# A change to a kernel

A Trainium2 kernel in raw Bass. Each change is traced through the code before it is run; then its result is given, and at the end why.

## The inputs

From the reference program:

~~~python
kernel_name = 'mk_adaln_d1_jaxref_r8_3bbc98'
_drawn_inputs = setup_inputs
def setup_inputs(seed: int=0):
    np.random.seed(seed)
    _w = jnp.asarray
    def _L0_attn_setup():
        import jax, jax.numpy as jnp
        import numpy as np
        EPS = 1e-06
        key = jax.random.key(seed)
        ks = jax.random.split(key, 8)
        b, n, d, h = (2, 256, 128, 16)
        std = 0.02
        x = jax.random.normal(ks[0], (b, n, d), jnp.float32)
        Wq = jax.random.normal(ks[1], (d, d), jnp.float32) * std
        Wk = jax.random.normal(ks[2], (d, d), jnp.float32) * std
        Wv = jax.random.normal(ks[3], (d, d), jnp.float32) * std
        Wo = jax.random.normal(ks[4], (d, d), jnp.float32) * std
        Wbet = jax.random.normal(ks[5], (d, h), jnp.float32) * std
        Wf = jax.random.normal(ks[6], (d, h), jnp.float32) * std
        norm_w = jnp.ones((d,), jnp.float32)
        return {'x': x, 'Wq': Wq, 'Wk': Wk, 'Wv': Wv, 'Wo': Wo, 'Wbet': Wbet, 'Wf': Wf, 'norm_w': norm_w}
    _L0_attn_in = _L0_attn_setup()
    def _L0_ffn_setup():
        import jax, jax.numpy as jnp
        import numpy as np
        B, S, DIM, FFN, E = (4, 256, 128, 512, 8)
        key = jax.random.key(seed)
        k0, k1, k2, k3 = jax.random.split(key, 4)
        scale = 0.02
        return {'hidden_states': jax.random.normal(k0, (B, S, DIM), jnp.float32), 'router_w': jax.random.normal(k1, (DIM, E), jnp.float32) * scale, 'router_b': jnp.zeros((E,), jnp.float32), 'w1': jax.random.normal(k2, (E, DIM, 2 * FFN), jnp.float32) * scale, 'w2': jax.random.normal(k3, (E, FFN, DIM), jnp.float32) * scale}
    _L0_ffn_in = _L0_ffn_setup()
    _L0_c = _w((lambda *s: np.random.randn(*s).astype(np.float32) * 0.05)(16, 128))
    _L0_wmod = _w((lambda *s: np.random.randn(*s).astype(np.float32) * 0.05)(128, 6 * 128) * 128 ** (-0.5))
    _d = {'L0_attn_x': _L0_attn_in['x'], 'L0_attn_Wq': _L0_attn_in['Wq'], 'L0_attn_Wk': _L0_attn_in['Wk'], 'L0_attn_Wv': _L0_attn_in['Wv'], 'L0_attn_Wo': _L0_attn_in['Wo'], 'L0_attn_Wbet': _L0_attn_in['Wbet'], 'L0_attn_Wf': _L0_attn_in['Wf'], 'L0_attn_norm_w': _L0_attn_in['norm_w'], 'L0_ffn_router_w': _L0_ffn_in['router_w'], 'L0_ffn_router_b': _L0_ffn_in['router_b'], 'L0_ffn_w1': _L0_ffn_in['w1'], 'L0_ffn_w2': _L0_ffn_in['w2'], 'L0_c': _L0_c, 'L0_wmod': _L0_wmod}
    _x0 = _d['L0_attn_x']
    _d['L0_attn_x'] = jax.random.normal(jax.random.fold_in(jax.random.key(seed), 1), (16, 256, 128), dtype=_x0.dtype)
    del _x0
    return _d
def setup_inputs(seed=0):
    import zlib
    import numpy as np
    out = dict(_drawn_inputs(seed))
    spreads = {'L0_attn_norm_w': (1.0, 0.6), 'L0_ffn_router_b': (0.0, 0.8)}
    factors = {'L0_attn_Wbet': 8.0,
     'L0_attn_Wf': 8.0,
     'L0_ffn_router_w': 8.0,
     'L0_ffn_w1': 8.0,
     'L0_ffn_w2': 8.0}
    for name, (base, spread) in spreads.items():
        noise = np.random.default_rng([zlib.crc32(name.encode()), seed]).standard_normal(out[name].shape)
        drawn = base * np.exp(spread * noise) if base else spread * noise
        out[name] = jnp.asarray(drawn.astype(out[name].dtype))
    for name, factor in factors.items():
        out[name] = (out[name] * factor).astype(out[name].dtype)
    return out
~~~

## The kernel

This version passes the check below. Parts that the changes do not touch are left out, as marked.

~~~python
from contextlib import ExitStack
import concourse.bass as bass
from concourse import mybir
F32 = mybir.dt.float32
I32 = mybir.dt.int32
U32 = mybir.dt.uint32
ALU = mybir.AluOpType
ACT = mybir.ActivationFunctionType
AX_X = mybir.AxisListType.X
P = 128
LN_EPS = 1e-5
K_EPS = 1e-12
O_EPS = 1e-6
def adaln_block(nc, x, Wq, Wk, Wv, Wo, Wbet, Wf, norm_w, router_w, router_b, w1, w2, c, wmod, out):
    B, N, D = x.shape
    H = Wbet.shape[1]
    HD = D // H
    E, _, F2 = w1.shape
    FF = F2 // 2
    FC = FF // P
    NHALF = 2
    HB = B // NHALF
    NTIME = N // P
    assert HB * H == P and N == 2 * P and D == P
    NT = HB * N // P
    PC = 4
    CT = NT // PC
    C = 4
    NCH = N // C
    GC = 4
    NG = NCH // GC
    SR = 16
    UR = 4
    NS = HD + C
    XR = 7
    YR = 8
    PG = NG - 1
    AT_SQUARES = (NG // 2 + 1) * GC + GC - 1
    AT_SUMS, AT_ROOTS, AT_ATTEND, AT_STATS, AT_ROWS = AT_SQUARES + 2, AT_SQUARES + 4, 50, 51, 55
    F_ATTEND, F_ROOT, F_TURN, F_GATES = 3, 8, 9, 15
    MOVE = 4
    SCAT = F_TURN + 3
    YIN = 12
    NF = NT + E - 1
    NFE = NF * P
    D1 = D + 1
    sorted_h = [nc.dram_tensor(f"sorted_h{s}", (NFE, D1), F32, kind="Internal").ap() for s in range(NTIME)]
    placed_y = [nc.dram_tensor(f"placed_y{s}", (NT * P + NFE, D), F32, kind="Internal").ap() for s in range(NTIME)]
    x_t = x.rearrange("b (s p) d -> p (b s) d", p=P)
    out_t = out.rearrange("b (s p) d -> s p b d", p=P)
    with ExitStack() as ctx:
        def sb(name, shape, dt=F32):
            return ctx.enter_context(nc.sbuf_tensor(name, shape, dt))
        sems = {}
        def sem(name, h=None):
            key = name if h is None else f"{name}{h}"
            if key not in sems:
                sems[key] = ctx.enter_context(nc.semaphore(key))
            return sems[key]
        X = sb("X", [P, B * N // P, D])
        XNB = sb("XN", [P, NT, D])
        big = sb("big", [P, 12288])
        RAW = big[:, 0:6144].rearrange("p (d x t) -> p d x t", d=HD, x=3)
        TMP = big[:, 6144:9216]
        QKV = big[:, 9216:12288].rearrange("p (r b x t) -> p r b x t", r=2, b=2, x=3)
# ... lines 66 to 68 left out
        HT = ph[:, 0:1024].rearrange("p (r t) -> p r t", r=2)
        BFT = ph[:, 1024:2048].rearrange("p (r b t) -> p r b t", r=2, b=2)
        WOG = ph[:, :].rearrange("p (b d) -> p b d", b=B)
        WP = sb("WP", [P, 3, D])
        WBF = sb("WBF", [P, H, 2])
        WBFR = sb("WBFR", [P, 2, H])
        WO = sb("WO", [P, D])
        NW = sb("NW", [P, 1])
        RW = sb("RW", [P, E])
        RB = sb("RB", [P, E])
        CT_ = sb("CT_", [P, B])
        MOD = sb("MOD", [P, 4, B])
        GATE = sb("GATE", [B, 2, D])
        ID = sb("ID", [P, P])
        LOWER = sb("LOWER", [P, P])
        ONES = sb("ONES", [P, P])
        prod_o = sb("prod_o", [P, 2, NS, GC * C * HD])
        K_ = [sb(f"K{h}", [P, N, HD]) for h in range(NHALF)]
        Q_ = [sb(f"Q{h}", [P, N, HD]) for h in range(NHALF)]
        X_ = [sb(f"X{h}", [P, N, 2 * HD]) for h in range(NHALF)]
        PD = [sb(f"PD{h}", [P, C, N]) for h in range(NHALF)]
        GAM = [sb(f"GAM{h}", [P, NCH]) for h in range(NHALF)]
        S_ = [sb(f"S{h}", [P, SR, HD, HD]) for h in range(NHALF)]
        p1 = [sb(f"p1{h}", [P, UR, C, HD, HD + 1]) for h in range(NHALF)]
        p2 = [sb(f"p2{h}", [P, HD, HD, C + 1]) for h in range(NHALF)]
        sm = sb("sm", [P, 8, N])
        st = sb("st", [P, NT, 6])
        mv = sb("mv", [P, NT, 2])
        ve = sb("ve", [P, NT])
        sd = sb("sd", [P, NT])
# ... lines 99 to 121 left out
        maxp = [sb(f"maxp{h}", [P, NT]) for h in range(NHALF)]
        tex = [sb(f"tex{h}", [P, NF], I32) for h in range(NHALF)]
        pos = [sb(f"pos{h}", [P, NT], U32) for h in range(NHALF)]
        bank = [ctx.enter_context(nc.psum_tensor(f"bank{i}", [P, 512], F32)) for i in range(8)]
        ATT_BANKS = [[bank[i] for i in (4, 5, 0, 1)], [bank[i] for i in (4, 5, 4, 5)]]
        TURN_BANKS = [[bank[i] for i in (0, 1, 0, 1)], [bank[4]] * 4]
        BACK_BANKS = [[bank[i] for i in (2, 3, 2, 3)], [bank[5]] * 4]
        block = ctx.enter_context(nc.Block())
        k1 = K_[1][:, :, :].rearrange("p t d -> p (t d)")
        WM = k1[:, 0:6 * D].rearrange("p (j f) -> p j f", j=6)
        CROW = k1[0:B, 6 * D:7 * D]
        CE = k1[0:B, 7 * D:8 * D]
        GTMP = k1[0:B, 8 * D:10 * D].rearrange("p (j d) -> p j d", j=2)
        po1 = prod_o[:, 1, :, :].rearrange("p a b -> p (a b)")
        L = po1[:, 0:NCH * C * C].rearrange("p (n a) -> p n a", n=NCH)
        BA = po1[:, NCH * C * C:NCH * C * C + 2 * N].rearrange("p (x t) -> p x t", x=2)
        OT = [X_[h][:, 0:P // 2, :].rearrange("p t d -> p (t d)").rearrange("p (b t) -> p b t", b=HB) for h in range(NHALF)]
        flatx = [X_[h][:, :, :].rearrange("p t d -> p (t d)") for h in range(NHALF)]
        H2 = [[flatx[h][:, HB * P + s * HB * D1:HB * P + (s + 1) * HB * D1].rearrange("p (n d) -> p n d", d=D1)
               for h in range(NHALF)] for s in range(NTIME)]
        YG = [[K_[h][:, s * P:(s + 1) * P, :].rearrange("p t d -> p (t d)").rearrange("p (n d) -> p n d", n=HB)
               for h in range(NHALF)] for s in range(NTIME)]
        OV = [[Q_[h][:, s * P:(s + 1) * P, :].rearrange("p t d -> p (t d)").rearrange("p (v t) -> p v t", v=HD)
               for h in range(NHALF)] for s in range(NTIME)]
        XG = [X[:, :, :].rearrange("p (b s) d -> p s b d", s=NTIME)[:, s, :, :] for s in range(NTIME)]
        XN1 = X_[1][:, 0:P, :].rearrange("p t d -> p (t d)").rearrange("p (n d) -> p n d", n=NT)
        XN = [XNB[:, :, :], XN1]
        SM = [sm, XNB[:, :, :].rearrange("p n d -> p (n d)").rearrange("p (x t) -> p x t", x=8)]
        SQO = [[XNB[:, h * HB:(h + 1) * HB, :].rearrange("p n d -> p (n d)").rearrange("p (t v) -> p t v", v=HD) for h in range(NHALF)],
               [flatx[h][:, HB * P + HB * D1:2 * HB * P + HB * D1].rearrange("p (t v) -> p t v", v=HD) for h in range(NHALF)]]
        flatq = [Q_[h][:, :, :].rearrange("p t d -> p (t d)") for h in range(NHALF)]
        XS = flatq[0][:, 0:XR * D1].rearrange("p (r d) -> p r d", r=XR)
        XST = flatq[1][:, 0:2 * P].rearrange("p (r d) -> p r d", r=2)
        YS = flatq[1][:, 2 * P:2 * P + YR * D].rearrange("p (r d) -> p r d", r=YR)
        GU, GUT = (S_[h][:, :, :, :].rearrange("p n v k -> p (n v k)").rearrange("p (r f) -> p r f", r=2) for h in range(NHALF))
        GB = WOG
        QK = prod_o[:, 0, :, :].rearrange("p a b -> p (a b)")
        PADS = TMP[:, 0:NF * D1].rearrange("p (n d) -> p n d", n=NF)
        H2T = K_[0][:, 0:P, :].rearrange("p t d -> p (t d)").rearrange("p (r t) -> p r t", r=2)
        def scale_outputs(engine, s):
            rn = sm[:, 4, :]
            for h in range(NHALF):
                engine.wait_ge(sem("prod_ready", h), (s + 1) * NG // 2)
                engine.tensor_tensor(OV[s][h], K_[h][:, s * P:(s + 1) * P, :].rearrange("p t v -> p v t"),
                                     rn[:, h * P:(h + 1) * P].unsqueeze(1).broadcast_to([P, HD, P]), ALU.mult)\
                    .then_inc(sem(f"ov_ready{h}_", s), 1)
        def move_outputs(queue, s):
            for h in range(NHALF):
                queue.wait_ge(sem(f"ov_ready{h}_", s), 1)
                if s == 0:
                    queue.wait_ge(sem("prod_ready", h), NG // 2)
                else:
                    queue.wait_ge(sem("att_ps", 0), 4)
                for b in range(HB):
                    queue.dma_start(OT[h][:, b, :], OV[s][h][b * H:(b + 1) * H, :, :]).then_inc(sem(f"ot_in{h}_", s), 16)
        def make_products(engine, g, h):
            k = g * NHALF + h
            if k >= 2:
                engine.wait_ge(sem("o_ps"), k - 1)
            elif k == 0:
                for hh in range(NHALF):
                    engine.wait_ge(sem("prep_done", hh), 1)
            slot = prod_o[:, k % 2, :, :].rearrange("p s (n i v) -> p s n i v", n=GC, i=C)
            for m in range(GC):
                n = g * GC + m
                engine.wait_ge(sem("s_ready", h), n + 1)
                q = Q_[h][:, n * C:(n + 1) * C, :].rearrange("p i k -> p k i").unsqueeze(3).broadcast_to([P, HD, C, HD])
                s_ = S_[h][:, n % SR, :, :].rearrange("p v k -> p k v").unsqueeze(2).broadcast_to([P, HD, C, HD])
                engine.tensor_tensor(slot[:, 0:HD, m, :, :], q, s_, ALU.mult)
            engine.wait_ge(sem("u_ready", h), (g + 1) * GC)
            u = X_[h][:, :, 0:HD].rearrange("p (n i) v -> p n i v", i=C)[:, g * GC:(g + 1) * GC, :, :]
            for d in range(C):
                w = PD[h][:, d, :].rearrange("p (n i) -> p n i", i=C)[:, g * GC:(g + 1) * GC, d:C]
                last = engine.tensor_tensor(slot[:, HD + d, :, d:C, :], w.unsqueeze(3).broadcast_to([P, GC, C - d, HD]),
                                            u[:, :, 0:C - d, :], ALU.mult)
            last.then_inc(sem("prod_ready", h), 1)
        def load_y(queue, s, q):
            if q == 0:
                for g in range((s + 1) * NF - YR, (s + 1) * NF):
                    queue.wait_ge(sem(f"ys_out{g % YR}"), 16 * (g // YR + 1))
            rows = placed_y[s][4 * q * P:4 * (q + 1) * P, :].rearrange("(n p) d -> p n d", p=P)
            queue.dma_start(YG[s][q // 2][:, q % 2 * 4:q % 2 * 4 + 4, :], rows).then_inc(sem(f"y_in{q}"), 16)
        def store_out(queue, s, q):
            queue.wait_ge(sem("out_ready", s), q + 1)
            queue.dma_start(out_t[s][:, 4 * q:4 * q + 4, :], XG[s][:, 4 * q:4 * q + 4, :]).then_inc(sem("stored"), 16)
        def shifted(queue, k):
            queue.wait_ge(sem("shifted"), 4 * (k + 1))
        def over(v):
            return v.unsqueeze(2).broadcast_to([P, N, HD])
        @block.sync
        def _(sp):
# ... lines 213 to 224 left out
            sp.dma_start(RW[:, :], router_w).then_inc(sem("wo_in"), 16)
            sp.dma_start(RB[:, :], router_b.rearrange("(a e) -> a e", a=1).broadcast_to([P, E])).then_inc(sem("wo_in"), 16)
            sp.wait_ge(sem("const_set"), 1)
            for s in range(NTIME):
# ... lines 229 to 266 left out
        def _(pe):
# ... lines 268 to 278 left out
            def turn_rows(k):
                h, pc = divmod(k, PC)
                pe.wait_ge(sem("xn_ready", h), CT * (pc + 1))
                if k >= 2:
                    pe.wait_ge(sem("ht_evac"), 2 * (k - 1))
                elif k == 0:
                    pe.wait_ge(sem("ct_ready"), 1)
                for i in range(CT):
                    m = pe.transpose(bank[(0, 7)[k % 2]][:, i * P:(i + 1) * P], XN[h][:, pc * CT + i, :], ID[:, :])
                m.then_inc(sem("xnt_ps"), 1)
# ... lines 289 to 342 left out
            def turn_rows2(k):
                s, q = divmod(k, 4)
                pe.wait_ge(sem("xn2_ready", s), 4 * (q + 1))
                if s == 0 and q >= 2:
                    shifted(pe, k - 2)
                elif s == 1 and q >= 1:
                    pe.wait_ge(sem("lg_part"), q)
                for i in range(4):
                    m = pe.transpose(TURN_BANKS[s][q][:, i * P:(i + 1) * P], XNB[:, 4 * q + i, :], ID[:, :])
                m.then_inc(sem("xn2t_ps"), 1)
            def router(k):
                s, q = divmod(k, 4)
                shifted(pe, k)
                for i in range(4):
                    t = i if s else 4 * q + i
                    m = pe.matmul(bank[4 if s else 5][:, t * E:(t + 1) * E], H2T[:, k % 2, i * P:(i + 1) * P], RW[:, :], start=True, stop=True)
                m.then_inc(sem("lg_ps", s), 1)
                if k == 4:
                    pe.wait_ge(sem("x1_ready", 1), 4)
                elif k >= 2:
                    pe.wait_ge(sem("h2_evac"), k if s else k - 1)
                for i in range(4):
                    m = pe.transpose(BACK_BANKS[s][q][:, i * P:(i + 1) * P], H2T[:, k % 2, i * P:(i + 1) * P], ID[:, :])
                m.then_inc(sem("h2_ps"), 1)
            def gate_rows(q):
                if q == 0:
                    pe.wait_ge(sem("h2_evac"), 8)
                else:
                    pe.wait_ge(sem("gb_evac"), q)
                for i in range(4):
                    b = 4 * q + i
                    m = pe.matmul(bank[5][:, i * P:(i + 1) * P], ID[0:B, b:b + 1].broadcast_to([B, P]), GATE[:, 1, :], start=True, stop=True)
                m.then_inc(sem("gb_ps"), 1)
            def rank(s):
                pe.wait_ge(sem("oh_ready", s), 1)
                ohf = oh[:, :, :].rearrange("p t e -> p (t e)")
                pe.matmul(bank[4][:, 0:NT * E], LOWER[:, :], ohf, start=True, stop=True)
                pe.matmul(bank[4][:, NT * E:2 * NT * E], ONES[:, :], ohf, start=True, stop=True).then_inc(sem("rank_ps", s), 1)
            for g in range(NG):
                if g == AT_ATTEND // GC - 1:
                    pe.wait_ge(sem("wog_ready"), B)
                    for q in range(4):
                        attend(0, q)
                if g == AT_ROWS // GC:
                    turn_rows2(0)
                    for q in range(4):
# ... lines 389 to 391 left out
                for h in range(NHALF):
                    sum_outputs(g, h)
                    if g == AT_ROWS // GC and h == 0:
                        rank(0)
            pe.wait_ge(sem("w1_in"), 16)
            pe.wait_ge(sem("w2_in"), 16)
            pe.wait_ge(sem("h2_evac"), 4)
            pe.wait_ge(sem("o_evac"), NG * NHALF)
            G = NTIME * NF
            expert = {}
            def turn_x(g):
                pe.wait_ge(sem(f"xs_in{g % XR}"), 16 * (g // XR + 1))
                if g >= 1:
                    pe.wait_ge(sem("xst_ready"), g)
                if g >= 4:
                    pe.wait_ge(sem("ys_ready"), g - 3)
                pe.transpose(bank[0][:, 0:P], XS[:, g % XR, 0:D], ID[:, :]).then_inc(sem("xt_ps"), 1)
            def hidden(g):
# ... lines 410 to 414 left out
                for k in range(2):
                    if g >= 2:
                        pe.wait_ge(sem("silu_a") if k == 0 else sem("gu_ready"), g - 1)
                    pe.matmul(bank[(1, 6)[g % 2] + k][:, :], XST[:, g % 2, :],
                              W1[:, bass.ds(expert[g], 1), k * FF:(k + 1) * FF],
# ... lines 420 to 422 left out
            def turn_g(g):
                pe.wait_ge(sem("gu_ready"), g + 1)
                if g >= 1:
                    pe.wait_ge(sem("gut_ready"), g)
                for k in range(FC):
                    m = pe.transpose(bank[3][:, k * P:(k + 1) * P], GU[:, g % 2, k * P:(k + 1) * P], ID[:, :])
                m.then_inc(sem("gut_ps"), 1)
            def second(g):
                pe.wait_ge(sem("gut_ready"), g + 1)
                if g >= 1:
                    pe.wait_ge(sem("ys_ready"), g)
                pe.wait_ge(sem("xst_ready"), min(g + 4, G))
                for k in range(FC):
                    m = pe.matmul(bank[0][:, P:P + D], GUT[:, g % 2, k * P:(k + 1) * P], W2[:, bass.ds(expert[g], 1), k, :],
                                  start=(k == 0), stop=(k == FC - 1))
                m.then_inc(sem("y_ps"), 1)
# ... lines 439 to 458 left out
        def _(pool):
            done = [0]
            def link(ins):
                done[0] += 1
                ins.then_inc(sem("pool_link"), 1)
                pool.wait_ge(sem("pool_link"), done[0])
# ... lines 465 to 480 left out
            for h in range(NHALF):
# ... lines 482 to 487 left out
                pool.wait_ge(sem("decays_ready", h), 1)
                pool.tensor_tensor(X_[h][:, :, HD:2 * HD], K_[h][:, :, :], over(w), ALU.mult).then_inc(sem("uw_started", h), 1)
                pool.wait_ge(sem("uw_started", h), 2)
                pool.wait_ge(sem("q_raw", h), 1)
# ... lines 492 to 505 left out
                pool.wait_ge(sem("kk_done", h), 1)
                pool.tensor_tensor(K_[h][:, :, :], K_[h][:, :, :], over(ce), ALU.mult).then_inc(sem("k_decayed", h), 1)
                pool.tensor_tensor(Q_[h][:, :, :], Q_[h][:, :, :], over(cs), ALU.mult).then_inc(sem("q_decayed", h), 1)
            pool.wait_ge(sem("q_decayed", 0), 1)
# ... lines 510 to 516 left out
            def sort_row(s, t):
                pool.indirect_dma_start(sorted_h[s], bass.IndirectOffsetOnAxis(ap=pos[s][:, t:t + 1], axis=0),
                                        H2[s][t // HB][:, t % HB, :], None).then_inc(sem("scattered", s), 16)
            for s in range(NTIME):
                for h in range(NHALF):
                    if s == 0:
                        pool.wait_ge(sem("prod_ready", h), NG // 2 + 1)
                    else:
                        pool.wait_ge(sem("sqo_used"), 2)
# ... lines 526 to 528 left out
                if s == 0:
                    pool.wait_ge(sem("pos_ready", 0), 1)
                    pool.wait_ge(sem("h2_evac"), 4)
                    for t in range(NT):
                        sort_row(0, t)
            for g in range(NTIME * NF):
# ... lines 535 to 538 left out
                if g == SCAT:
                    pool.wait_ge(sem("pos_ready", 1), 1)
                    pool.wait_ge(sem("h2_evac"), 8)
                    for t in range(NT):
                        sort_row(1, t)
        @block.scalar
        def _(act):
            act.wait_ge(sem("c_in"), 16)
            act.activation(CE[:, :], CROW[:, :], ACT.Silu).then_inc(sem("ce_ready"), 1)
            act.wait_ge(sem("ct_ps"), 1)
            act.activation(CT_[:, :], bank[0][:, 0:B], ACT.Copy).then_inc(sem("ct_ready"), 1)
            act.wait_ge(sem("mod_ps"), 1)
            m4 = bank[1][:, 0:4 * B].rearrange("p (j b) -> p j b", j=4)
            act.activation(MOD[:, :, :], m4, ACT.Copy).then_inc(sem("mod_ready"), 1)
            act.wait_ge(sem("mod_ready"), 1)
            for j in (1, 3):
                act.activation(MOD[:, j, :], MOD[:, j, :], ACT.Identity, bias=1.0).then_inc(sem("mod_ready"), 1)
            roots = [0]
            def root(dst, src):
                roots[0] += 1
                act.wait_ge(sem("root_in"), roots[0])
                act.activation(dst, src, ACT.Sqrt).then_inc(sem("root_out"), 1)
            def modulate(dst, src, k, h, pc, j, done):
                for b2 in range(2):
                    b = h * HB + 2 * pc + b2
                    act.activation(dst[:, k % 2, b2 * N:(b2 + 1) * N], src[:, b2 * N:(b2 + 1) * N], ACT.Identity,
                                   scale=MOD[:, j + 1, b:b + 1], bias=MOD[:, j, b:b + 1]).then_inc(done, 1)
            def shift(k):
                h, pc = divmod(k, PC)
                if k == 0:
                    act.wait_ge(sem("mod_ready"), 3)
                act.wait_ge(sem("xnt_ps"), k + 1)
                if k >= 2:
                    act.wait_ge(sem("proj_ps"), 4 * (k - 1))
                modulate(HT, bank[(0, 7)[k % 2]], k, h, pc, 0, sem("ht_evac"))
# ... lines 574 to 586 left out
            def prepare(h):
                for r in range(2):
                    act.wait_ge(sem(f"raw_in{r}_", h), 64 * PC // 2)
                act.activation(K_[h][:, :, :], RAW[:, :, 1, :].rearrange("p d t -> p t d"), ACT.Square).then_inc(sem("ksq"), 1)
                act.activation(Q_[h][:, :, :], RAW[:, :, 0, :].rearrange("p d t -> p t d"), ACT.Copy).then_inc(sem("q_raw", h), 1)
                act.activation(SM[h][:, 0:2, :], BA[:, :, :], ACT.Sigmoid).then_inc(sem("ba_ready"), 1)
                act.wait_ge(sem("ba_ready"), h + 1)
                act.activation(SM[h][:, 0, :], SM[h][:, 0, :], ACT.Copy, scale=2.0).then_inc(sem("beta_ready", h), 1)
                root(SM[h][:, 3, :], SM[h][:, 2, :])
            root(sd[:, :], ve[:, :])
# ... lines 597 to 602 left out
                    prepare(0)
            prepare(1)
            def ubar(h, n):
                if n >= UR:
                    act.wait_ge(sem("u_ready", h), n - UR + 2)
                act.activation(p1[h][:, n % UR:n % UR + 2, :, :, HD],
                               X_[h][:, n * C:(n + 2) * C, 0:HD].rearrange("p (n i) v -> p n i v", n=2), ACT.Copy)\
                    .then_inc(sem("ubar_in", h), 1)
            def decay(h, n):
                act.wait_ge(sem("s_ready", h), n + 1)
                act.activation(p2[h][:, :, :, C], S_[h][:, n % SR, :, :], ACT.Copy, scale=GAM[h][:, n:n + 1])\
                    .then_inc(sem("decayed", h), 1)
            def out_group(g, h):
                k = g * NHALF + h
                act.wait_ge(sem("o_ps"), k + 1)
                act.wait_ge(sem("s_ready", h), min((g + 1) * GC + 1, NCH))
                act.activation(K_[h][:, g * GC * C:(g + 1) * GC * C, :],
                               bank[6 + k % 2][:, 0:GC * C * HD].rearrange("p (t v) -> p t v", v=HD), ACT.Copy)\
                    .then_inc(sem("o_evac"), 1)
            def squares(s):
                act.wait_ge(sem("o_evac"), (s + 1) * NG // 2 * NHALF)
                if s == 1:
                    for h in range(NHALF):
                        act.wait_ge(sem("prod_ready", h), NG)
                for h in range(NHALF):
                    act.activation(SQO[s][h], K_[h][:, s * P:(s + 1) * P, :], ACT.Square).then_inc(sem("sqo"), 1)
            for h in range(NHALF):
                act.wait_ge(sem("prep_done", h), 1)
                ubar(h, 0)
                ubar(h, 2)
            def rows(k):
                s, q = divmod(k, 4)
                act.wait_ge(sem("h2_ps"), k + 1)
                if k == 4:
                    act.wait_ge(sem("sqo_used"), 2)
                act.activation(H2[s][q // 2][:, q % 2 * 4:q % 2 * 4 + 4, 0:D], BACK_BANKS[s][q][:, :].rearrange("p (n d) -> p n d", n=4), ACT.Copy)\
                    .then_inc(sem("h2_evac"), 1)
            LAGG = 2
            for n in range(NCH):
                if n % 2 == 0 and n >= 2 and n + 2 < NCH:
                    for h in range(NHALF):
                        ubar(h, n + 2)
                for h in range(NHALF):
                    if n < NCH - 1:
                        decay(h, n)
                if n % GC == GC - 1 and n // GC >= LAGG:
                    for h in range(NHALF):
                        out_group(n // GC - LAGG, h)
                if n == AT_SQUARES:
                    squares(0)
                if n == AT_SUMS + 1:
                    root(sm[:, 3, :], sm[:, 2, :])
# ... lines 655 to 658 left out
            def exponentials(s):
                act.wait_ge(sem("lsub"), s + 1)
                act.activation(ex[:, :, :], ex[:, :, :], ACT.Exp).then_inc(sem("lexp"), 1)
            def gate_evac(q):
                act.wait_ge(sem("gb_ps"), q + 1)
                act.activation(GB[:, 4 * q:4 * q + 4, :], bank[5][:, :].rearrange("p (n d) -> p n d", n=4), ACT.Copy)\
                    .then_inc(sem("gb_evac"), 1)
            for g in range(NG - LAGG, NG):
                for h in range(NHALF):
                    out_group(g, h)
# ... lines 669 to 671 left out
            G = NTIME * NF
            def silu(g):
                act.wait_ge(sem("h_ps"), 2 * g + 1)
                if g >= 2:
                    act.wait_ge(sem("gut_ps"), g - 1)
                act.activation(GU[:, g % 2, :], bank[(1, 6)[g % 2]][:, :], ACT.Silu).then_inc(sem("silu_a"), 1)
            def gut(g):
                act.wait_ge(sem("gut_ps"), g + 1)
                if g >= 2:
                    act.wait_ge(sem("y_ps"), g - 1)
                act.activation(GUT[:, g % 2, :], bank[3][:, :], ACT.Copy).then_inc(sem("gut_ready"), 1)
            for g in range(G + 1):
                if g < G:
# ... lines 685 to 696 left out
        def _(dve):
            done = [0]
            def link(ins):
                done[0] += 1
                ins.then_inc(sem("dve_link"), 1)
                dve.wait_ge(sem("dve_link"), done[0])
            roots = [0]
            def ask_root(var, t):
                roots[0] += 1
                dve.tensor_copy(t, var).then_inc(sem("root_in"), 1)
                dve.wait_ge(sem("root_in"), roots[0])
            def rsqrt(var, sroot, y, t):
                dve.wait_ge(sem("root_out"), roots[0])
                link(dve.reciprocal(y, sroot))
                link(dve.tensor_tensor(t, y, y, ALU.mult))
                link(dve.tensor_tensor(t, t, var, ALU.mult))
                link(dve.tensor_scalar(t, t, -0.5, 1.5, ALU.mult, ALU.add))
                dve.tensor_tensor(y, y, t, ALU.mult).then_inc(sem("roots_ready"), 1)
                dve.wait_ge(sem("roots_ready"), roots[0])
            def stats(tile, ready, tiles):
                for t in tiles:
                    T = tile(t)
                    if ready == "xn_ready" and T % 4 == 0:
                        dve.wait_ge(sem(f"x_in{T // 4}"), 16)
                    last = dve.bn_stats(st[:, t, :], X[:, T, :])
                link(last)
            def variances():
                for t in range(NT):
                    last = dve.bn_aggr(mv[:, t, :], st[:, t, :])
                link(last)
                link(dve.tensor_scalar(ve[:, :], mv[:, :, 1], LN_EPS, None, ALU.add))
                ask_root(ve[:, :], y2[:, :])
            def scale(h, tile, XN, ready, tiles):
                if ready == "xn2_ready" and h == 1:
                    dve.wait_ge(sem("xn2t_ps"), 4)
                for t in tiles:
                    dve.tensor_scalar(XN[:, t, :], X[:, tile(t), :], mv[:, t, 0:1], yy[:, t:t + 1], ALU.subtract, ALU.mult)\
                        .then_inc(sem(ready, h), 1)
            def normalise(h):
                def tile(t):
                    return h * NT + t
                stats(tile, "xn_ready", range(NT))
                variances()
                rsqrt(ve[:, :], sd[:, :], yy[:, :], y2[:, :])
                scale(h, tile, XN[h], "xn_ready", range(NT))
# ... lines 742 to 753 left out
            def prepare(h):
                K, XX = K_[h], X_[h]
# ... lines 756 to 758 left out
                def at(v, i, j=None):
                    return v.rearrange("p (n i) -> p n i", i=C)[:, :, i:(j or i + 1)]
# ... lines 761 to 779 left out
                link(dve.scalar_tensor_tensor(out=rn, in0=beta, scalar=-1.0, in1=cs, op0=ALU.mult, op1=ALU.mult))
                dve.tensor_copy(GAM[h][:, :].unsqueeze(2), at(cs, C - 1)).then_inc(sem("decays_ready", h), 1)
                dve.wait_ge(sem("decays_ready", h), 1)
                Lf = L[:, :, :]
# ... lines 784 to 803 left out
                for j in range(C - 1):
# ... lines 805 to 810 left out
                    if j < C - 2:
                        link(ins)
                    else:
                        ins.then_inc(sem("prep_done", h), 1)
                        dve.wait_ge(sem("prep_done", h), 1)
# ... lines 816 to 826 left out
                                         in1=WO[:, :], op0=ALU.mult, op1=ALU.mult).then_inc(sem("wog_ready"), 1)
            prepare(1)
            for h in range(NHALF):
                dve.memset(S_[h][:, 0, :, :], 0.0).then_inc(sem("s_ready", h), 1)
            def from_state(h, n):
                dve.wait_ge(sem("s_ready", h), n + 1)
                s_ = S_[h][:, n % SR, :, :].unsqueeze(1).broadcast_to([P, C, HD, HD])
                w = X_[h][:, n * C:(n + 1) * C, HD:2 * HD].unsqueeze(2).broadcast_to([P, C, HD, HD])
                dve.tensor_tensor(p1[h][:, n % UR, :, :, 0:HD], s_, w, ALU.mult).then_inc(sem("seq_w", h), 1)
            def sum_u(h, n):
                dve.wait_ge(sem("seq_w", h), n + 1)
                dve.wait_ge(sem("ubar_in", h), n // 2 + 1)
                dve.tensor_reduce(X_[h][:, n * C:(n + 1) * C, 0:HD], p1[h][:, n % UR, :, :, :], AX_X, ALU.add)\
                    .then_inc(sem("u_ready", h), 1)
            def outer(h, n):
                if n == 0:
                    dve.wait_ge(sem("k_decayed", h), 1)
                dve.wait_ge(sem("u_ready", h), n + 1)
                u = X_[h][:, n * C:(n + 1) * C, 0:HD].rearrange("p i v -> p v i").unsqueeze(2).broadcast_to([P, HD, HD, C])
                k = K_[h][:, n * C:(n + 1) * C, :].rearrange("p i k -> p k i").unsqueeze(1).broadcast_to([P, HD, HD, C])
                dve.tensor_tensor(p2[h][:, :, :, 0:C], u, k, ALU.mult).then_inc(sem("seq_k", h), 1)
            def next_state(h, n):
                dve.wait_ge(sem("seq_k", h), n + 1)
                dve.wait_ge(sem("decayed", h), n + 1)
                if n + 1 >= SR:
                    dve.wait_ge(sem("prod_ready", h), (n + 1 - SR) // GC + 1)
                dve.tensor_reduce(S_[h][:, (n + 1) % SR, :, :], p2[h][:, :, :, :], AX_X, ALU.add).then_inc(sem("s_ready", h), 1)
            def sums_of_squares(s):
                ms = sm[:, 2, :]
                for h in range(NHALF):
                    dve.wait_ge(sem("sqo"), 2 * s + h + 1)
                    last = dve.tensor_reduce(ms[:, h * P:(h + 1) * P], SQO[s][h], AX_X, ALU.add)
                last.then_inc(sem("sqo_used"), 1)
                dve.wait_ge(sem("sqo_used"), s + 1)
                link(dve.tensor_scalar(ms, ms, 1.0 / HD, O_EPS, ALU.mult, ALU.add))
                ask_root(ms, sm[:, 5, :])
            def attend(s, q):
                dve.wait_ge(sem("att_ps", s), q + 1)
                xr = XG[s][:, 4 * q:4 * q + 4, :]
                dve.tensor_tensor(xr, xr, ATT_BANKS[s][q][:, :].rearrange("p (n d) -> p n d", n=4), ALU.add)\
                    .then_inc(sem("x1_ready", s), 1)
            def logits():
                dve.wait_ge(sem("lg_ps", 0), 4)
                dve.tensor_tensor(lg[:, :, :], bank[5][:, 0:NT * E].rearrange("p (t e) -> p t e", e=E),
                                  RB[:, :].unsqueeze(1).broadcast_to([P, NT, E]), ALU.add).then_inc(sem("lg_ready", 0), 1)
                dve.wait_ge(sem("lg_ready", 0), 1)
            def logits_part(q):
                dve.wait_ge(sem("lg_ps", 1), q + 1)
                dve.tensor_tensor(lg[:, 4 * q:4 * q + 4, :], bank[4][:, 0:4 * E].rearrange("p (t e) -> p t e", e=E),
                                  RB[:, :].unsqueeze(1).broadcast_to([P, 4, E]), ALU.add).then_inc(sem("lg_part"), 1)
            def route(s):
                l3 = [P, NT, E]
                if s == 1:
                    dve.wait_ge(sem("lg_part"), 4)
                link(dve.tensor_reduce(lmx[:, :], lg[:, :, :], AX_X, ALU.max))
                top = lmx[:, :].unsqueeze(2).broadcast_to(l3)
                dve.tensor_tensor(ex[:, :, :], lg[:, :, :], top, ALU.subtract).then_inc(sem("lsub"), 1)
                link(dve.tensor_tensor(oh[:, :, :], lg[:, :, :], top, ALU.is_equal))
                link(dve.tensor_tensor(oh[:, :, :], oh[:, :, :], rev[:, :].unsqueeze(1).broadcast_to(l3), ALU.mult))
                link(dve.tensor_reduce(lm[:, :], oh[:, :, :], AX_X, ALU.max))
                dve.tensor_tensor(oh[:, :, :], rev[:, :].unsqueeze(1).broadcast_to(l3), lm[:, :].unsqueeze(2).broadcast_to(l3), ALU.is_equal)\
                    .then_inc(sem("oh_ready", s), 1)
            def probability(s):
                dve.wait_ge(sem("lexp"), s + 1)
                link(dve.tensor_reduce(posf[:, :], ex[:, :, :], AX_X, ALU.add))
                link(dve.reciprocal(maxp[s][:, :], posf[:, :]))
# ... lines 893 to 905 left out
            def tiles_experts(s):
                link(dve.tensor_tensor(cmp[:, :, :], ij[:, :].unsqueeze(2).broadcast_to([P, NF, E]),
                                       cu8[:, :].unsqueeze(1).broadcast_to([P, NF, E]), ALU.is_ge))
                link(dve.tensor_reduce(texf[:, :], cmp[:, :, :], AX_X, ALU.add))
                dve.tensor_scalar(tex[s][:, :], texf[:, :], float(E - 1), None, ALU.min).then_inc(sem("tex_ready", s), 1)
            def sorted_places(s):
                ranks = bank[4]
                link(dve.tensor_tensor(exc[:, :, :], exc[:, :, :], tot[:, :, :], ALU.subtract))
                link(dve.tensor_tensor(exc[:, :, :], exc[:, :, :], ba8[:, :].unsqueeze(2).broadcast_to([P, E, NT]), ALU.add))
                link(dve.tensor_tensor(t8[:, :, :], exc[:, :, :].rearrange("p e t -> p t e"),
                                       ranks[:, 0:NT * E].rearrange("p (t e) -> p t e", e=E), ALU.add))
                link(dve.tensor_tensor(t8[:, :, :], t8[:, :, :], oh[:, :, :], ALU.mult))
                link(dve.tensor_reduce(posf[:, :], t8[:, :, :], AX_X, ALU.add))
                dve.tensor_copy(pos[s][:, :], posf[:, :]).then_inc(sem("pos_ready", s), 1)
                dve.wait_ge(sem("pos_ready", s), 1)
            def shift2(k):
                dve.wait_ge(sem("xn2t_ps"), k + 1)
                if k >= 2:
                    dve.wait_ge(sem("h2_ps"), k - 1)
                for i in range(4):
                    b = 4 * (k % 4) + i
                    dve.tensor_scalar(H2T[:, k % 2, i * P:(i + 1) * P], TURN_BANKS[k // 4][k % 4][:, i * P:(i + 1) * P],
                                      MOD[:, 3, b:b + 1], MOD[:, 2, b:b + 1], ALU.mult, ALU.add).then_inc(sem("shifted"), 1)
            def first_tile(t):
                return NTIME * t
            def second_tile(t):
                return NTIME * t + 1
# ... lines 933 to 969 left out
            G = NTIME * NF
            def xst(g):
                dve.wait_ge(sem("xt_ps"), g + 1)
                if g >= 2:
                    dve.wait_ge(sem("h_ps"), 2 * (g - 1))
                dve.tensor_copy(XST[:, g % 2, :], bank[0][:, 0:P]).then_inc(sem("xst_ready"), 1)
                dve.wait_ge(sem(f"xs_in{g % XR}"), 16 * (g // XR + 1))
                dve.tensor_copy(place[:, g:g + 1], XS[:, g % XR, D:D1]).then_inc(sem("place_ready"), 1)
            def gate_u(g):
                dve.wait_ge(sem("silu_a"), g + 1)
                dve.wait_ge(sem("h_ps"), 2 * g + 2)
                dve.tensor_tensor(GU[:, g % 2, :], GU[:, g % 2, :], bank[(2, 7)[g % 2]][:, :], ALU.mult)\
                    .then_inc(sem("gu_ready"), 1)
            def ys(g):
                dve.wait_ge(sem("y_ps"), g + 1)
                if g >= YR:
                    dve.wait_ge(sem(f"ys_out{g % YR}"), 16 * (g // YR))
                dve.tensor_copy(YS[:, g % YR, :], bank[0][:, P:P + D]).then_inc(sem("ys_ready"), 1)
            def finish(s, q):
# ... lines 989 to 994 left out
                else:
                    y4 = yg[:, q % 2 * 4:q % 2 * 4 + 4, :]
                    last = dve.tensor_tensor(y4, y4, GB[:, 4 * q:4 * q + 4, :], ALU.mult)
                last.then_inc(sem("y_scaled"), 1)
                dve.wait_ge(sem("y_scaled"), 4 * s + q + 1)
                xr = XG[s][:, 4 * q:4 * q + 4, :]
                dve.tensor_tensor(xr, xr, yg[:, q % 2 * 4:q % 2 * 4 + 4, :], ALU.add).then_inc(sem("out_ready", s), 1)
            xst(0)
            for g in range(G + 2):
# ... lines 1004 to 1045 left out
_INS = ["L0_attn_x", "L0_attn_Wq", "L0_attn_Wk", "L0_attn_Wv", "L0_attn_Wo", "L0_attn_Wbet", "L0_attn_Wf", "L0_attn_norm_w",
        "L0_ffn_router_w", "L0_ffn_router_b", "L0_ffn_w1", "L0_ffn_w2", "L0_c", "L0_wmod"]
_OUTS = [((16, 256, 128), "float32")]
def kernel(**inputs):
# ... lines 1050 to 1055 left out
    for name in _INS:
        a = _np.ascontiguousarray(inputs[name])
        arrays[f"in_{name}_dram"] = a
        args.append(nc.dram_tensor(f"in_{name}_dram", a.shape, _mybir.dt.from_np(a.dtype), kind="ExternalInput").ap())
    for i, (shape, dtype) in enumerate(_OUTS):
        dt = _mybir.dt.from_np(_np.dtype(dtype))
        args.append(nc.dram_tensor(f"out_{i}_dram", shape, dt, kind="ExternalOutput").ap())
# ... lines 1063 to 1067 left out
~~~

## The check

Each version is built for the chip and then run in the instruction-level simulator with its race detector on. The run must end, and the outputs must be finite and agree with the reference within bounds. A version can fail by a data race, a semaphore race, a deadlock, NaN or inf, wrong values, a read of memory that it has not written, or a refusal by the build. The simulator fills memory that was never written with NaN and refuses most reads of bytes that still belong to an earlier tile.

## Change 1, to the kernel above

~~~diff
--- before.py
+++ after.py
@@ -89,7 +89,8 @@
         PD = [sb(f"PD{h}", [P, C, N]) for h in range(NHALF)]
         GAM = [sb(f"GAM{h}", [P, NCH]) for h in range(NHALF)]
         S_ = [sb(f"S{h}", [P, SR, HD, HD]) for h in range(NHALF)]
-        p1 = [sb(f"p1{h}", [P, UR, C, HD, HD + 1]) for h in range(NHALF)]
+        U_ = [sb(f"U{h}", [P, SR, HD, C]) for h in range(NHALF)]
+        p1 = [sb(f"p1{h}", [P, UR, HD, C, HD + 1]) for h in range(NHALF)]
         p2 = [sb(f"p2{h}", [P, HD, HD, C + 1]) for h in range(NHALF)]
         sm = sb("sm", [P, 8, N])
         st = sb("st", [P, NT, 6])
@@ -125,7 +126,11 @@
         bank = [ctx.enter_context(nc.psum_tensor(f"bank{i}", [P, 512], F32)) for i in range(8)]
         ATT_BANKS = [[bank[i] for i in (4, 5, 0, 1)], [bank[i] for i in (4, 5, 4, 5)]]
         TURN_BANKS = [[bank[i] for i in (0, 1, 0, 1)], [bank[4]] * 4]
-        BACK_BANKS = [[bank[i] for i in (2, 3, 2, 3)], [bank[5]] * 4]
+        BACK_BANKS = [[bank[4]] * 4, [bank[5]] * 4]
+        def staged_w(h, n):
+            return bank[2 + n // GC % 2][:, h * 2 * GC * C * HD + n % GC * C * HD:][:, 0:C * HD].rearrange("p (i k) -> p i k", i=C)
+        def staged_k(h, n):
+            return bank[2 + n // GC % 2][:, (h * 2 + 1) * GC * C * HD + n % GC * C * HD:][:, 0:C * HD].rearrange("p (k i) -> p k i", i=C)
         block = ctx.enter_context(nc.Block())
         k1 = K_[1][:, :, :].rearrange("p t d -> p (t d)")
         WM = k1[:, 0:6 * D].rearrange("p (j f) -> p j f", j=6)
@@ -189,11 +194,12 @@
                 s_ = S_[h][:, n % SR, :, :].rearrange("p v k -> p k v").unsqueeze(2).broadcast_to([P, HD, C, HD])
                 engine.tensor_tensor(slot[:, 0:HD, m, :, :], q, s_, ALU.mult)
             engine.wait_ge(sem("u_ready", h), (g + 1) * GC)
-            u = X_[h][:, :, 0:HD].rearrange("p (n i) v -> p n i v", i=C)[:, g * GC:(g + 1) * GC, :, :]
+            r = g * GC % SR
             for d in range(C):
                 w = PD[h][:, d, :].rearrange("p (n i) -> p n i", i=C)[:, g * GC:(g + 1) * GC, d:C]
-                last = engine.tensor_tensor(slot[:, HD + d, :, d:C, :], w.unsqueeze(3).broadcast_to([P, GC, C - d, HD]),
-                                            u[:, :, 0:C - d, :], ALU.mult)
+                last = engine.tensor_tensor(slot[:, HD + d, :, d:C, :].rearrange("p n i v -> p n v i"),
+                                            w.unsqueeze(2).broadcast_to([P, GC, HD, C - d]),
+                                            U_[h][:, r:r + GC, :, 0:C - d], ALU.mult)
             last.then_inc(sem("prod_ready", h), 1)
         def load_y(queue, s, q):
             if q == 0:
@@ -359,8 +365,8 @@
                 m.then_inc(sem("lg_ps", s), 1)
                 if k == 4:
                     pe.wait_ge(sem("x1_ready", 1), 4)
-                elif k >= 2:
-                    pe.wait_ge(sem("h2_evac"), k if s else k - 1)
+                elif k >= 1:
+                    pe.wait_ge(sem("h2_evac"), k)
                 for i in range(4):
                     m = pe.transpose(BACK_BANKS[s][q][:, i * P:(i + 1) * P], H2T[:, k % 2, i * P:(i + 1) * P], ID[:, :])
                 m.then_inc(sem("h2_ps"), 1)
@@ -375,6 +381,8 @@
                 m.then_inc(sem("gb_ps"), 1)
             def rank(s):
                 pe.wait_ge(sem("oh_ready", s), 1)
+                if s == 0:
+                    pe.wait_ge(sem("h2_evac"), 4)
                 ohf = oh[:, :, :].rearrange("p t e -> p (t e)")
                 pe.matmul(bank[4][:, 0:NT * E], LOWER[:, :], ohf, start=True, stop=True)
                 pe.matmul(bank[4][:, NT * E:2 * NT * E], ONES[:, :], ohf, start=True, stop=True).then_inc(sem("rank_ps", s), 1)
@@ -606,8 +614,19 @@
                 if n >= UR:
                     act.wait_ge(sem("u_ready", h), n - UR + 2)
                 act.activation(p1[h][:, n % UR:n % UR + 2, :, :, HD],
-                               X_[h][:, n * C:(n + 2) * C, 0:HD].rearrange("p (n i) v -> p n i v", n=2), ACT.Copy)\
+                               X_[h][:, n * C:(n + 2) * C, 0:HD].rearrange("p (n i) v -> p n v i", n=2), ACT.Copy)\
                     .then_inc(sem("ubar_in", h), 1)
+            def stage(h, g):
+                t = slice(g * GC * C, (g + 1) * GC * C)
+                side = bank[2 + g % 2][:, h * 2 * GC * C * HD:(h + 1) * 2 * GC * C * HD]
+                if g >= 2:
+                    act.wait_ge(sem("seq_k", h), (g - 1) * GC)
+                act.activation(side[:, 0:GC * C * HD].rearrange("p (t k) -> p t k", k=HD), X_[h][:, t, HD:2 * HD], ACT.Copy)\
+                    .then_inc(sem("staged", h), 1)
+                if g == 0:
+                    act.wait_ge(sem("k_decayed", h), 1)
+                act.activation(side[:, GC * C * HD:2 * GC * C * HD].rearrange("p (n k i) -> p n k i", n=GC, k=HD),
+                               K_[h][:, t, :].rearrange("p (n i) k -> p n k i", n=GC), ACT.Copy).then_inc(sem("staged", h), 1)
             def decay(h, n):
                 act.wait_ge(sem("s_ready", h), n + 1)
                 act.activation(p2[h][:, :, :, C], S_[h][:, n % SR, :, :], ACT.Copy, scale=GAM[h][:, n:n + 1])\
@@ -630,6 +649,7 @@
                 act.wait_ge(sem("prep_done", h), 1)
                 ubar(h, 0)
                 ubar(h, 2)
+                stage(h, 0)
             def rows(k):
                 s, q = divmod(k, 4)
                 act.wait_ge(sem("h2_ps"), k + 1)
@@ -645,6 +665,9 @@
                 for h in range(NHALF):
                     if n < NCH - 1:
                         decay(h, n)
+                if n % GC == 0 and n // GC + 1 < NG:
+                    for h in range(NHALF):
+                        stage(h, n // GC + 1)
                 if n % GC == GC - 1 and n // GC >= LAGG:
                     for h in range(NHALF):
                         out_group(n // GC - LAGG, h)
@@ -830,20 +853,22 @@
                 dve.memset(S_[h][:, 0, :, :], 0.0).then_inc(sem("s_ready", h), 1)
             def from_state(h, n):
                 dve.wait_ge(sem("s_ready", h), n + 1)
-                s_ = S_[h][:, n % SR, :, :].unsqueeze(1).broadcast_to([P, C, HD, HD])
-                w = X_[h][:, n * C:(n + 1) * C, HD:2 * HD].unsqueeze(2).broadcast_to([P, C, HD, HD])
+                if n % GC == 0:
+                    dve.wait_ge(sem("staged", h), 2 * (n // GC) + 1)
+                s_ = S_[h][:, n % SR, :, :].unsqueeze(2).broadcast_to([P, HD, C, HD])
+                w = staged_w(h, n).unsqueeze(1).broadcast_to([P, HD, C, HD])
                 dve.tensor_tensor(p1[h][:, n % UR, :, :, 0:HD], s_, w, ALU.mult).then_inc(sem("seq_w", h), 1)
             def sum_u(h, n):
                 dve.wait_ge(sem("seq_w", h), n + 1)
                 dve.wait_ge(sem("ubar_in", h), n // 2 + 1)
-                dve.tensor_reduce(X_[h][:, n * C:(n + 1) * C, 0:HD], p1[h][:, n % UR, :, :, :], AX_X, ALU.add)\
+                dve.tensor_reduce(U_[h][:, n % SR, :, :], p1[h][:, n % UR, :, :, :], AX_X, ALU.add)\
                     .then_inc(sem("u_ready", h), 1)
             def outer(h, n):
-                if n == 0:
-                    dve.wait_ge(sem("k_decayed", h), 1)
+                if n % GC == 0:
+                    dve.wait_ge(sem("staged", h), 2 * (n // GC) + 2)
                 dve.wait_ge(sem("u_ready", h), n + 1)
-                u = X_[h][:, n * C:(n + 1) * C, 0:HD].rearrange("p i v -> p v i").unsqueeze(2).broadcast_to([P, HD, HD, C])
-                k = K_[h][:, n * C:(n + 1) * C, :].rearrange("p i k -> p k i").unsqueeze(1).broadcast_to([P, HD, HD, C])
+                u = U_[h][:, n % SR, :, :].unsqueeze(2).broadcast_to([P, HD, HD, C])
+                k = staged_k(h, n).unsqueeze(1).broadcast_to([P, HD, HD, C])
                 dve.tensor_tensor(p2[h][:, :, :, 0:C], u, k, ALU.mult).then_inc(sem("seq_k", h), 1)
             def next_state(h, n):
                 dve.wait_ge(sem("seq_k", h), n + 1)
~~~

### Trace

1. Hunks in order.
 - New SBUF `U_[h]` [P, 16, 8, 4]; `p1` reordered to [P, UR, HD, C, HD+1].
 - `BACK_BANKS[0]` moves from banks 2/3 to bank 4; `staged_w` and `staged_k` name slices of banks 2 and 3.
 - `make_products` reads u from `U_` instead of `X_`.
 - `router` waits `h2_evac >= k`; `rank(0)` waits `h2_evac >= 4`.
 - `ubar` writes in (n v i) order; new ACT function `stage` with semaphore `staged{h}`.
 - `stage(h, 0)` follows `ubar(h, 2)`; `stage(h, n // GC + 1)` runs at each n%4==0.
 - `from_state`, `sum_u` and `outer` use `staged_w`, `U_` and `staged_k`.

2. Space. HD=8, NCH=64, NG=16. `U_` adds 2 * 16*8*4*4 = 4096 bytes; `p1` keeps its size. Printed tensors come to roughly 203,000 bytes a partition, against about 212,992 usable (224 KiB less 16 KiB, per the Trainium skill's SBUF page). Lines 99 to 121 declare the rest (`lg`, `ex`, `oh`, `cmp`, ...), so the total cannot be formed. The tensors used there are small by their shapes; nothing printed shows an overflow.

3. Shapes and indices. `staged_w(h, n)` begins at h*256 + (n%4)*32 and takes 32 columns, as [4, 8]; `staged_k` begins at h*256 + 128 + (n%4)*32, as [8, 4]. The maximum is 256+128+96+32 = 512, one bank. `stage` writes (t k) with t = 16 tokens, so chunk m begins at m*32, matching; K is written (n k i), matching [k, i]. `from_state` computes [v, i, k] = S[v,k]*w[i,k]; the reduction gives [v, i], the layout of `U_`. `outer` broadcasts u over k as [v, k, i]. The window products use [n, v, i] on both sides. The algebra holds. Each new DVE multiply in `from_state` and `outer` has one PSUM input and one SBUF input, which is legal; Pool reads only `U_`, which is SBUF.

4. `U_` ring. Does `sum_u(h, 16)` overwrite slot 0 before `make_products` group 0 has read it? `from_state(h, 16)` waits `s_ready >= 17`, so `next_state(h, 15)` is complete, and that waited `prod_ready >= (16-16)//4+1 = 1`. At n=63, `next_state(h, 62)` waited (63-16)//4+1 = 12, covering group 11, chunks 44..47; slot 15 last held chunk 47. Closed by the wait in `next_state`.

5. `ubar` ring. `ubar(h, n)` waits `u_ready >= n-2`, so for n=4 chunks 0 and 1 are reduced before slots 0 and 1 are refilled. The index order changed, not the count. X_ columns 0:HD now stay unmodified, and no printed reader still expects solved u there.

6. Bank 4 as the return bank. `attend(0, 0)` used bank 4, and its DVE read precedes `xn2_ready`, since `variances` needs all sixteen tiles, which `turn_rows2(0)` awaits. Router trip k=1 waits `h2_evac >= 1` before rewriting bank 4, k=3 waits 3. For s=1, k=5 waits 5 as before, in bank 5; k=4 keeps the `x1_ready` wait. `rank(0)` waits 4, so ACT's last evacuation is over. ACT's `rows` must run for those counts; its call lines 655 to 658 are left out. The logits in bank 5 are a separate bank.

7. Refill of banks 2 and 3 in steady state. At n=4, `stage(0, 2)` writes bank 2, which also holds half 1 of group 0. Its own wait names only `seq_k{0} >= 4`. Is DVE still reading half 1 there? ACT's earlier `decay(1, 4)` waited `s_ready{1} >= 5`, thus `next_state(1, 3)`, thus `outer(1, 3)`. ACT is strict FIFO, so that read is over. The same holds at n=56 for group 15: `decay(1, 56)` needs `outer(1, 55)`, the end of group 13.

8. Readers of a freshly staged bank. Could DVE begin group 2 while ACT still writes `stage(1, 2)`? `from_state(0, 8)` follows `next_state(0, 7)`, which waits `decayed{0} >= 8`, and ACT issues that decay after both stages of n=4 in a FIFO queue. This closes for g >= 2. For g=1, `stage(1, 1)` is issued at n=0, ahead of `decay(0, 1)`; `from_state(0, 4)` needs `decayed{0} >= 4`. It also closes.

9. Group 0 has no earlier decay to lean on. ACT's order is: wait `prep_done0`, ubar, ubar, W copy of half 0 (`staged0`=1), wait `k_decayed0`, K copy (2), wait `prep_done1`, ubar, ubar, W copy of half 1 (`staged1`=1), wait `k_decayed1`, K copy (2). All four copies write bank 2 (`bank[2 + g % 2]`, g=0) on all 128 partitions.
 DVE finishes `prepare(1)`, does the memsets, then runs `from_state(h, 0)`. For h=0 it waits `s_ready0 >= 1`, set by its own memset, and `staged0 >= 1`. It reads `staged_w(0, 0)`, columns 0..31 of bank 2. Does anything place this read after ACT's writes at columns 128..255, 256..383 and 384..511? `staged0 >= 1` covers only the first copy. `prep_done1` places ACT's half 1 copies after a DVE instruction that precedes the read, so they fall in the same stretch of time.

10. Does the hidden DVE loop order rescue this? The call sequence is among the lines left out. Whatever it is, `from_state(1, 0)` precedes `outer(1, 0)`, because `outer` waits `u_ready`, which `sum_u` produces after `seq_w`. So `from_state(1, 0)` can rely on `staged1 >= 1` alone, and ACT's next instruction, the K copy of half 1 into the same bank, waits only on `k_decayed{1}` from Pool. Neither is ordered after the other. Beginning with half 1 leaves this pair exposed; beginning with half 0 adds the pairs of step 9.

11. Does disjointness of columns excuse it? The Trainium skill's PSUM page says ScalarE and VectorE on one bank and quadrant collide even at different columns, and the hardware does not arbitrate. A ScalarE write against a VectorE read raises the error. So the unordered pair is a bank conflict.

12. Other reuse. `move_outputs` overwrites X_ tokens 0..63 only after `prod_ready >= 8`, past the stages of groups 0..3. `out_group` rewrites K_ on ACT, the same engine that staged it, after `s_ready`. The deadlock check: `stage(h, 0)` needs `k_decayed`, produced by Pool after `kk_done`, with no dependence on later ACT work printed. `stage(1, 1)` needs nothing new. No cycle is seen.

13. Weighing. Algebra, rings and steady-state banks hold; the space total is open but likely fits. The first group has ACT writing bank 2 while DVE reads it, with no semaphore between them, whatever the loop order. The forecast is a data race in the form of a PSUM bank conflict at chunk 0.

Verdict before the run: it fails with a data race (chance of passing: 12 in 100).

### Result

The version failed with a data race.

~~~text
PsumBankConflict: PSUM bank conflict (core 0): DVE READ(bank2) and the earlier Activation WRITE(bank2) both use PSUM bank 2, partitions 0-31, and nothing orders them: the earlier instruction is Activation instruction #73 and engine DVE is only synchronized with Activation instructions through #68.
Prior Instruction I-5308 : ACT Activation wait:S[k_decayed1]>=1 out=[dt.float32@bank2_set+384:[[512, 128], [1, 128]]] in=[dt.float32@K1_set:[[2048, 128], [32, 4], [1, 8], [8, 4]], 0, 1, 0] func=ActivationFunctionType.Copy  update:S[staged1]++1
Current Instruction I-6534 : DVE TensorTensor wait:S[staged0]>=1 out=[dt.float32@p10_set:[[1152, 128], [9, 32], [1, 8]]] in=[dt.float32@S0_set:[[1024, 128], [8, 8], [0, 4], [1, 8]], dt.float32@bank2_set:[[512, 128], [0, 8], [1, 32]]] op=AluOpType.mult  update:S[seq_w0]++1
~~~

## Trying a fix

Steps 9 to 11 found this fault. Activation #73, which raises `staged1` at bank2+384, is step 10's K copy of half 1; DVE's I-6534 is `from_state(0, 0)`, which waits only `staged0` >= 1. The repair must put all four group 0 copies before DVE's first bank 2 read.

~~~diff
--- before.py
+++ after.py
@@ -855,5 +855,6 @@
                 dve.wait_ge(sem("s_ready", h), n + 1)
                 if n % GC == 0:
-                    dve.wait_ge(sem("staged", h), 2 * (n // GC) + 1)
+                    for hh in range(NHALF):
+                        dve.wait_ge(sem("staged", hh), 2 * (n // GC) + 2)
                 s_ = S_[h][:, n % SR, :, :].unsqueeze(2).broadcast_to([P, HD, C, HD])
                 w = staged_w(h, n).unsqueeze(1).broadcast_to([P, HD, C, HD])
~~~

Both `staged` counts at 2 put every group 0 copy before either half's first read. At later groups the wait repeats what `decayed` already implies, so it should add no cycle there. At chunk 0 it needs `k_decayed1`, which `outer(1, 0)` needed anyway; Pool's left-out lines probably ask nothing later of DVE. The stricter `h2_evac` waits around bank 4 remain the main risk, since the calls of `rows` are left out. Chance of passing: 77 in 100.

The patched version passed the check.

The pass confirms the order and the absence of a cycle, on which the forecast guessed at Pool's left-out lines; the patched version was not run on a chip. The patch cures the fault and gives up the overlap of group 0's staging with half 0's first product. The try's "must put all four" is too strict: each copy needs an order against each of DVE's bank 2 reads, and a copy that feeds only a later read could instead wait for the earlier one. The `staged` wait in `outer` is now redundant and could go.

## Why change 1 failed

The Trainium skill's PSUM page sets the rule by bank × quadrant, so disjoint columns excuse nothing. The earlier kernel read w and k from SBUF `X_` and `K_`, so this pair did not exist. A chip would be harmed if the accesses overlapped: the page reports `PSUM_COLLISION`, and colliding readers mostly get wrong data (this kernel on a chip: not run).

The trace in hindsight. Step 9 decided it, naming the reported pair; step 11 supplied the bank rule. Step 10 is false in "`from_state(1, 0)` can rely on `staged1 >= 1` alone": if the unseen loop ran `next_state(0, 0)` first, its `decayed0 >= 1` wait would cover all four copies, since ACT issues that decay after them. `from_state(0, 0)` would still be exposed. Step 1's "at each n%4==0" overlooks the guard `n // GC + 1 < NG`, which leaves out n=60. Step 2 is false in "roughly 203,000 bytes": the printed `sb` declarations sum to 198,844. Its "Lines 99 to 121 declare the rest" overlooks `ph`, at least 2,048 columns by its printed slices, which likely comes from lines 66 to 68. The failing run settles that the build fits; the patched version's pass settles the deadlock doubt of step 12 and the bank 4 reuse of step 6, which rested partly on left-out `rows` calls. No second fault showed.

To carry over. Two accesses by different engines to one PSUM bank and 32-partition quadrant need an order, whatever columns they touch. When ScalarE stages operands in a PSUM bank that VectorE reads, check that each write there is ordered before or after each read, the other half's columns and the refills included.
